# A change to a kernel

A Trainium2 kernel in raw Bass. Each change is traced through the code before it is run; then its result is given, and at the end why.

## The inputs

From the reference program:

~~~python
kernel_name = 'mk_gps_d2_gnn_r8_799b79'
~~~

The reference program's inputs, by name, type and shape:

~~~text
x: float32 [1250, 1024]
src: int32 [21250]
dst: int32 [21250]
L0_gnn_W: float32 [1024, 1024]
L0_gnn_b: float32 [1024]
L0_mix_Wq: float32 [1024, 1024]
L0_mix_bq: float32 [1024]
L0_mix_Wk: float32 [1024, 1024]
L0_mix_bk: float32 [1024]
L0_mix_Wv: float32 [1024, 1024]
L0_mix_bv: float32 [1024]
L0_mix_Wo: float32 [1024, 1024]
L0_mix_bo: float32 [1024]
L0_mix_projection: float32 [16, 256, 64]
L0_ffn_router_gate: float32 [1024, 8]
L0_ffn_gate_w: float32 [8, 1024, 512]
L0_ffn_up_w: float32 [8, 1024, 512]
L0_ffn_down_w: float32 [8, 512, 1024]
L1_gnn_W_self0: float32 [1024, 1024]
L1_gnn_W_neigh0: float32 [1024, 1024]
L1_gnn_b0: float32 [1024]
L1_gnn_W_self1: float32 [1024, 1024]
L1_gnn_W_neigh1: float32 [1024, 1024]
L1_gnn_b1: float32 [1024]
L1_mix_Wq: float32 [1024, 1024]
L1_mix_bq: float32 [1024]
L1_mix_Wk: float32 [1024, 1024]
L1_mix_bk: float32 [1024]
L1_mix_Wv: float32 [1024, 1024]
L1_mix_bv: float32 [1024]
L1_mix_Wo: float32 [1024, 1024]
L1_mix_bo: float32 [1024]
L1_mix_P: float32 [16, 64, 64]
L1_ffn_w12: float32 [8, 512, 1024]
L1_ffn_w3: float32 [8, 1024, 256]
L1_ffn_gate_w: float32 [8, 1024]
~~~

## The kernel

This version passes the check below. Parts that the changes do not touch are left out, as marked.

~~~python
from contextlib import ExitStack
import concourse.bass as bass
from concourse import mybir
F32 = mybir.dt.float32
F32R = mybir.dt.float32r
I32 = mybir.dt.int32
U32 = mybir.dt.uint32
ALU = mybir.AluOpType
ACT = mybir.ActivationFunctionType
AX = mybir.AxisListType.X
P = 128
T = 1250
# ... lines 13 to 16 left out
KD = D // P
HALF = 512
QC = 256
NQ = D // QC
NH, HD = 16, 64
F0 = 256
# ... lines 23 to 28 left out
CH = [(0, 418), (418, 416), (834, 416)]
AC = 250
UNIT = 2048
# ... lines 32 to 44 left out
B1 = 0
B2 = B1 + 161 * 64
KVO = B2 + NT * D
PTO = KVO + NH * 2 * P
B3 = PTO + KD * F0
ARENA = B3 + NT * D
class Arena:
    def __init__(self, buffers):
        self.buffers = buffers
    def __getitem__(self, index):
        parts, cols = index
        start, t = [x for x in self.buffers if x[0] <= cols.start][-1]
        return t[parts, cols.start - start:cols.stop - start]
class Chain:
    def __init__(self, eng, sem):
        self.eng, self.sem, self.n = eng, sem, 0
# ... lines 61 to 64 left out
    def sync(self):
        self.eng.wait_ge(self.sem, self.n)
class Bank:
    def __init__(self, tensor, full, free, size=3):
        self.t, self.full, self.free, self.size, self.n = tensor, full, free, size, 0
    def take(self, pe):
        if self.n >= self.size:
            pe.wait_ge(self.free, self.n - self.size + 1)
        self.n += 1
        return self.t[:, (self.n - 1) % self.size, :]
    def read(self, eng):
        eng.wait_ge(self.full, self.n + 1)
        self.n += 1
        return self.t[:, (self.n - 1) % self.size, :]
# ... lines 79 to 84 left out
def build(nc, A, out):
    ctx = ExitStack()
    with ctx:
        def sb(name, shape, dt=F32):
            return ctx.enter_context(nc.sbuf_tensor(name, shape, dt))
        def sem(name):
            return ctx.enter_context(nc.semaphore(name))
        def dram(name, shape, dt=F32):
            return nc.dram_tensor(name, shape, dt).ap()
        with nc.sbuf_tensor("b1", [P, B2 - B1], F32) as b1, nc.sbuf_tensor("b2", [P, B3 - B2], F32) as b2:
            pass
        FR = Arena([(B1, sb("b1_split", [P, B2 - B1], F32R)), (B2, sb("b2_split", [P, B3 - B2], F32R))])
        F = Arena([(B1, b1), (B2, b2), (B3, sb("b3", [P, ARENA - B3]))])
        WS = sb("WS", [P, 2, UNIT])
        with nc.sbuf_tensor("WH_plain", [P, 2, 2 * UNIT], F32) as WHF:
            pass
        WH = sb("WH", [P, 2, 2 * UNIT], F32R)
        RB = sb("RB", [P, 4, HALF])
        BI = sb("BI", [P, 2, QC])
        ident = sb("ident", [P, P])
        ones = sb("ones", [P, P])
        low = sb("low", [P, P])
        up = sb("up", [P, P])
        ecnt = sb("ecnt", [P, GROUPS])
        eidx = sb("eidx", [P, GROUPS], I32)
        dcol = sb("dcol", [P, NT])
        dinv = sb("dinv", [P, NT])
        gate_sb = sb("gate_sb", [P, KD, E])
        bcol = sb("bcol", [P, 2, KD])
        hs8 = sb("hs8", [P, 8])
        nr8 = sb("nr8", [P, 8])
        wk = sb("wk", [P, 2, NT])
        gidx = sb("gidx", [P, 2, NT], I32)
        tok = sb("tok", [P, NT])
        rowno = sb("rowno", [P, P])
        tile0 = [sb("tile0_0", [P, E * 4 + 1]), sb("tile0_1", [P, BLK * 2 + 1])]
        dmaxf = sb("dmaxf", [P, 1])
        dmax = sb("dmax", [P, 1], I32)
        dumpc = sb("dumpc", [P, 1])
        tidx = sb("tidx", [P, 34], I32)
# ... lines 125 to 130 stand in the diff
        at_d = dram("at_d", [TABLE, 1])
        xn_d = dram("xn_d", [T, D])
        x2_d = dram("x2_d", [T, D])
        xm_d = dram("xm_d", [T, D])
        xs_d = dram("xs_d", [T, D])
        hs_d = dram("hs_d", [T, D])
        key_d = dram("key_d", [GROUPS, P])
        deg_d = dram("deg_d", [1, T])
        y_d = [dram("y0_d", [E * CAPR, D]), dram("y1_d", [BLK * 256, D])]
        rbf = RB[:, :, :].rearrange("p a b -> p (a b)")
        def rows(at, t=F):
            return t[0:R, at:at + NT * D].rearrange("p (i d) -> p i d", d=D)
        def cols(at, t=F):
            return t[:, at:at + KD * T].rearrange("p (k t) -> p k t", t=T)
        def split_ring(g):
            first_q, after_q = mark["q_pieces"]
            at = (B1 if first_q <= g < after_q else KVO) + (g % 4) * 2 * PIECE
# ... lines 148 to 150 left out
        def row_pieces(at):
            return [cols(at)[:, 4 * kh:4 * kh + 4, i * R:(i + 1) * R]
                    for q in range(NQ) for i in range(NT) for kh in range(2)]
        def col_pieces(at):
            return [cols(at)[:, 2 * kq:2 * kq + 2, c * AC:(c + 1) * AC]
                    for q in range(NQ) for c in range(T // AC) for kq in range(4)]
        def pair(at, q, b):
            return rows(at)[:, 2 * b:2 * b + 2, q * QC:(q + 1) * QC]
        def dpair(t, q, b):
            return t[2 * b * R:2 * (b + 1) * R, q * QC:(q + 1) * QC].rearrange("(t p) n -> p t n", p=R)
        def two(ap):
            return ap.rearrange("p (t n) -> p t n", t=2)
        KV = F[:, KVO:PTO].rearrange("p (h f d) -> p h f d", h=NH, f=2)
        PT = F[:, PTO:B3].rearrange("p (k f) -> p k f", f=F0)
        proj = [half[:, pr * 2 * F0:(pr + 1) * 2 * F0] for half in (F[:, PTO:B3], WHF[:, 1, 0:UNIT])
# ... lines 166 to 171 stand in the diff
            return PA if step % 2 == 0 else PS[:, 0:2, :]
        def kv_acc(pr):
            return PA if pr % 2 == 0 else PS[:, 0:2, :]
        kvbd = PT[:, :, P:2 * P]
        pbd = PT[:, :, 0:P]
        gcn_b = F[:, PTO:PTO + D]
        degs = F[:, PTO:PTO + T]
        v_heads = F[0:R, B1:B2].rearrange("p (n d) -> p n d", d=HD)
# ... lines 180 to 183 left out
        def key_rows(c):
            return F[:, B3 + (c % 2) * EQC * P:B3 + (c % 2 + 1) * EQC * P]
# ... lines 186 to 201 left out
        def ffn_shape(layer):
            return ((E, 4, CAPR // 4, 512, B1), (BLK, 2, P, 256, B3))[layer]
# ... lines 204 to 232 left out
        def y_slot(layer, n):
            s = n % YRING[layer]
            if layer == 1:
                at = B3 + s * D
            elif s >= 4:
                return rbf[0:R, (s - 4) * D:(s - 3) * D]
            elif n < 12:
                at = B1 + (6 + s) * D
            else:
                at = (PTO, PTO + D, B1 + 8 * D, B1 + 9 * D)[s]
            return F[0:R, at:at + D]
        v_full, v_free = sem("v_full"), sem("v_free")
# ... lines 245 to 249 left out
        dv, pl, ac = sem("dve_step"), sem("pool_step"), sem("act_step")
# ... lines 251 to 258 left out
                                                      ("edges_in", "small_in", "pt_in", "gate_in", "rg1_in"))
        gcn_b_in, p1_in = sem("gcn_b_in"), sem("p1_in")
        consts = sem("consts")
        key_ready = sem("key_ready")
        eidx_ready, zero_ready, table_zero, scattered = (sem(n) for n in
                                                         ("eidx_ready", "zero_ready", "table_zero", "scattered"))
        ln_var, ln_std, xn_ready = (sem(n) for n in ("ln_var", "ln_std", "xn_ready"))
        xn_st = [sem(f"xn_st{i}") for i in range(NB)]
# ... lines 267 to 275 stand in the diff
        deg_stored, dg_in, dg_sqrt = sem("deg_stored"), sem("dg_in"), sem("dg_sqrt")
        dmax_ready = sem("dmax_ready")
        rt_full = sem("rt_full")
        sm_in, sm_exp, route_ready = (sem(n) for n in ("sm_in", "sm_exp", "route_ready"))
        gates_ready, nsel_ready = sem("gates_ready"), sem("nsel_ready")
        hot_ready = sem("hot_ready")
        xe_full = [sem("xe_full0"), sem("xe_full1")]
        th_done, hh_done, hl_done = sem("th_done"), sem("hh_done"), sem("hl_done")
# ... lines 284 to 291 left out
        mark = {"q_pieces": (0, 0)}
# ... lines 293 to 301 left out
        def _(pe):
            v, s = Bank(PV, v_full, v_free), Bank(PS, s_full, s_free)
# ... lines 304 to 322 left out
            def piece_used(mm, ends_bank):
                if ends_bank:
                    mm.then_inc(v_full, 1)
                    xs_end.append((v_full, v.n))
                else:
                    mm.then_inc(xs_used, 1)
# ... lines 329 to 334 left out
            def turn_tile(row):
                for k0 in (0, 4):
                    bank = s.take(pe)
                    for k in range(4):
                        mm = pe.transpose(bank[:, k * R:(k + 1) * R], row[:, (k0 + k) * P:(k0 + k + 1) * P],
                                          ident[0:R, 0:R])
                    mm.then_inc(s_full, 1)
# ... lines 342 to 346 left out
            def route_pair(layer, b):
# ... lines 348 to 350 left out
                for t in range(2):
                    i = 2 * b + t
                    for k in range(KD):
                        mm = pe.matmul(PA[0:R, 0, i * E:(i + 1) * E], xn_cols(layer, b)[:, k, t * R:(t + 1) * R],
                                       gate_sb[:, k, :], start=(k == 0), stop=(k == KD - 1))
                if b == NB - 1:
                    mm.then_inc(rt_full, 1)
            def linear_rows(name, bias=True, lead=None, between=None):
                mark[name] = v.n
                for q in range(NQ):
# ... lines 361 to 363 left out
                    for b in range(NB):
# ... lines 365 to 370 left out
                        for t in range(2):
                            for kh in range(2):
                                x = [h.rearrange("p (k t) -> p k t", k=4) for h in piece()]
                                for k in range(4):
                                    mm = three(bank[0:R, t, :], [h[:, k, :] for h in x],
# ... lines 376 to 383 left out
            def linear_cols():
                for q in range(NQ):
                    u = unit("split")
                    w = [h.rearrange("p (k n) -> p k n", k=KD) for h in unit_parts(u)]
                    for c in range(T // AC):
                        bank = v.take(pe)
                        for kq in range(4):
                            x = [h.rearrange("p (k t) -> p k t", k=2) for h in piece()]
                            for k2 in range(2):
                                k = 2 * kq + k2
                                for m in range(2):
                                    mm = three(bank[:, m * AC:(m + 1) * AC],
# ... lines 396 to 410 left out
            def neighbours_cols(parts, base, dt):
                for c in range(T // AC):
                    u = unit("counts")
                    at = count_rows(u).bitcast(dt)
                    for f in range(KD):
# ... lines 416 to 418 left out
                        for j in range(NT):
                            for a, part in enumerate(parts):
                                mm = pe.matmul(bank[:, 0:AC], part[:, j, f * P:(f + 1) * P].bitcast(dt), at[:, j, :],
                                               start=(j + a == 0), stop=(j + a == NT))
                        mm.then_inc(v_full, 1)
                    u.end = (v_full, v.n)
            def row_tokens(layer):
# ... lines 426 to 428 left out
                for n in range(2 * NT):
                    if n % HOTS == 0:
                        pe.wait_ge(hot_ready, (layer * 2 * NT + n) // HOTS + 1)
                    mm = pe.matmul(bank[0:r, 0:blocks * tiles], at_row[:, n, :], at_tile[:, n, :],
                                   start=(n == 0), stop=(n == 2 * NT - 1))
                mm.then_inc(v_full, 1)
                mark["rows", layer] = v.n
            def experts(layer):
# ... lines 437 to 440 left out
                def turn_bank(b, k):
# ... lines 442 to 445 left out
                    for t in range(tiles):
                        mm = pe.transpose(bank[:, t * r:(t + 1) * r], xe[0:r, t, k * P:(k + 1) * P],
                                          ident[0:r, 0:r])
                    mm.then_inc(t_full, 1)
                    if k == KD - 1:
                        gather_end[layer, b] = (t_full, tr.n)
                def project(b, mh, which, full):
# ... lines 453 to 457 left out
                    for m in range(2):
                        bank = ring.take(pe)
                        for k in range(KD):
                            mm = three(bank[:, 0:wid], [h[:, k, m * P:(m + 1) * P] for h in w],
                                       [xeT[:, a, k, 0:wid] for a in range(2)], k == 0, k == KD - 1)
                        mm.then_inc(ring.full, 1)
# ... lines 464 to 472 left out
                def down(b, full):
                    pe.wait_ge(hl_done, hidden_base + mt * (b + 1))
                    dcols = UNIT // mt
                    for nd in range(D // dcols):
                        u = unit("split")
                        w = [h.rearrange("p (k n) -> p k n", k=mt) for h in unit_parts(u)]
                        for t in range(tiles):
                            for n0 in range(0, dcols, HALF):
# ... lines 481 to 483 left out
                                for k in range(mt if t < full else 1):
                                    if t >= full:
                                        mm = pe.matmul(bank[0:r, :], hT[:, 0, 0, 0:r], w[0][:, 0, n0:n0 + HALF],
                                                       start=True, stop=True)
                                        continue
                                    mm = three(bank[0:r, :], [hT[:, a, k, t * r:(t + 1) * r] for a in range(2)],
                                               [h[:, k, n0:n0 + HALF] for h in w], k == 0, k == mt - 1)
                                mm.then_inc(ring.full, 1)
# ... lines 492 to 501 left out
                def sized(b, step):
                    if layer == 1:
                        step(tiles)
                        return
                    before = (v.n, s.n, tr.n), (units[:], places[:], staged[:]), dict(count), dict(y_at)
                    with pe.If(chosen[b] < (tiles - 1) * r + 1):
                        step(tiles - 1)
# ... lines 509 to 513 left out
                    with pe.Else():
                        step(tiles)
# ... lines 516 to 539 left out
            linear_rows("v0", lead=lambda b: lead_norm(b, 0, rows(B3)))
            def turn_heads(n):
                pe.wait_ge(qn_done, n + 1)
                bank = s.take(pe)
                for kk in range(2):
                    for t in range(2):
                        mm = pe.transpose(bank[:, (2 * kk + t) * R:(2 * kk + t + 1) * R],
                                          RB[0:R, n % 2, t * QC + kk * P:t * QC + (kk + 1) * P], ident[0:R, 0:R])
                mm.then_inc(s_full, 1)
# ... lines 549 to 556 left out
            for n in range(KD * NT + 2):
                if n < KD * NT:
                    pr, i = divmod(n, NT)
                    if n == KD // 2 * NT:
                        pe.wait_ge(pt_in, 32)
                    pe.matmul(v.take(pe)[0:R, :], cols(B3)[:, pr, i * R:(i + 1) * R], proj[pr],
                              start=True, stop=True).then_inc(v_full, 1)
                if n >= 2:
                    m = n - 2
                    pr, i = divmod(m, NT)
                    pe.wait_ge(v_free, mark["kp"] + m + 1)
                    if i == 0 and pr >= 2:
                        pe.wait_ge(kv_free, 2 * (pr - 1))
                    for hh in range(2):
                        at = i * NH + 2 * pr + hh
                        for f in range(2):
                            mm = pe.matmul(kv_acc(pr)[:, hh, f * P:(f + 1) * P].rearrange("p (c d) -> p c d", c=2),
                                           RB[0:R, m % 4, hh * F0 + f * P:hh * F0 + (f + 1) * P],
                                           v_heads[:, at:161:160 - at, :],
                                           start=(i == 0 and f == 0), stop=(i == NT - 1),
                                           skip_group_check=True)
                    mm.then_inc(kp_used, 1)
            pe.wait_ge(kv_free, NH)
            mark["q_pieces"] = (count["piece"], count["piece"] + NQ * NPIECE)
            linear_rows("q", between=lambda n: turn_heads(NQ * NB + n - 2) if n >= 2 else None)
# ... lines 582 to 618 stand in the diff
            mark["xl_gcn"] = count["piece"]
            for c in range(T // AC):
                u = unit("counts")
                at = count_rows(u).bitcast(F32)
                bank = v.take(pe)
                for j in range(NT):
                    mm = pe.matmul(bank[:, 0:AC], ones[0:R, :], at[:, j, :], start=(j == 0), stop=(j == NT - 1))
                mm.then_inc(v_full, 1)
                u.end = (v_full, v.n)
            pe.wait_ge(v_free, v.n)
            for g in range(3):
                bank = v.take(pe)
                for q in range(min(4, NT - 4 * g)):
                    i = 4 * g + q
                    mm = pe.transpose(bank[0:R, q * P:(q + 1) * P], rbf[:, i * R:(i + 1) * R], ident[:, :])
                mm.then_inc(v_full, 1)
            def neighbours_rows(dt):
                for c in range(T // AC):
                    u = unit("counts")
                    at = count_rows(u).bitcast(dt)
                    for half in range(2):
                        if c == 0:
                            pe.wait_ge(rl_done, NT * (1 + half))
                        for t in range(2):
                            bank = v.take(pe)
                            for j in range(NT):
                                for a, part in enumerate((rows(B2, FR), rows(B1, FR))):
                                    mm = pe.matmul(bank[0:R, :], at[:, j, t * R:(t + 1) * R],
                                                   part[:, j, half * HALF:(half + 1) * HALF].bitcast(dt),
                                                   start=(j + a == 0), stop=(j + a == NT))
                            mm.then_inc(v_full, 1)
                    u.end = (v_full, v.n)
# ... lines 651 to 661 left out
            for a in range(3):
                for g in range(3):
                    bank = v.take(pe)
                    for q in range(min(4, NT - 4 * g)):
                        mm = pe.transpose(bank[0:E, q * R:(q + 1) * R], gts[:, a, 4 * g + q, :], ident[0:R, 0:R])
                    mm.then_inc(v_full, 1)
            pe.matmul(v.take(pe)[0:R, 0:2 * NT * E], ones[0:R, 0:R],
                      rbf[0:R, 1024 + NT * E:1024 + 3 * NT * E], start=True, stop=True).then_inc(v_full, 1)
            pe.wait_ge(v_free, v.n)
            gT = F[:, B2:B2 + 3 * T].rearrange("p (a t) -> p a t", t=T)
            for n in range(2 * NT):
                k, i = divmod(n, NT)
                for c0 in range(0, T, HALF):
                    cn = min(HALF, T - c0)
                    pe.matmul(v.take(pe)[0:R, 0:cn], gT[:, 1 + k, i * R:(i + 1) * R], gT[:, 0, c0:c0 + cn],
                              start=True, stop=True).then_inc(v_full, 1)
            row_tokens(0)
            experts(0)
            linear_rows("v1", lead=lambda b: lead_norm(b, 2 * NT, rows(B1)))
            pe.wait_ge(small_in, 32)
            linear_cols()
            pe.wait_ge(v_free, v.n)
            pe.wait_ge(p1_in, 16)
            mark["kp1"] = v.n
            for n in range(2 * NT + 2):
                if n < 2 * NT:
                    i, half = divmod(n, 2)
                    bank = v.take(pe)
                    for q in range(4):
                        pr = 4 * half + q
                        mm = pe.matmul(bank[0:R, q * P:(q + 1) * P], cols(B3)[:, pr, i * R:(i + 1) * R],
                                       pbd[:, pr, :], start=True, stop=True)
                    mm.then_inc(v_full, 1)
                if n >= 2:
                    m = n - 2
                    i, half = divmod(m, 2)
                    pe.wait_ge(v_free, mark["kp1"] + m + 1)
                    for q in range(4):
                        pr = 4 * half + q
                        mm = pe.matmul(PA[:, half, q * P:(q + 1) * P], RB[0:R, m % 4, q * P:(q + 1) * P],
                                       rows(B1)[:, i, pr * P:(pr + 1) * P], start=(i == 0 and q == 0),
                                       stop=(i == NT - 1), skip_group_check=True)
                    mm.then_inc(kp_used, 1)
            linear_cols()
            pe.wait_ge(v_free, v.n)
            pe.wait_ge(kvbd_ready, NH)
            mark["qp1"] = v.n
            for n in range(3 * KD + 2):
                if n < 3 * KD:
                    pr, c = divmod(n, 3)
                    c0, cn = CH[c]
                    pe.matmul(v.take(pe)[:, 0:cn], pbd[:, pr, :], cols(B3)[:, pr, c0:c0 + cn],
                              start=True, stop=True).then_inc(v_full, 1)
                if n >= 2:
                    m = n - 2
                    pr, c = divmod(m, 3)
                    pe.wait_ge(v_free, mark["qp1"] + m + 1)
# ... lines 719 to 754 left out
            pe.matmul(bank[0:R, P:P + NT * E], ones[0:R, 0:R], osum, start=True, stop=True).then_inc(v_full, 1)
# ... lines 756 to 759 left out
        def _(sp):
# ... lines 761 to 780 left out
            def bias(vec, q):
                n = n_bias[0]
                n_bias[0] += 1
                if n >= 2:
                    sp.wait_ge(v_free, bias_end[n - 2])
# ... lines 786 to 811 left out
            for q in range(NQ):
                square(A["L0_mix_Wk"], q)
                bias(A["L0_mix_bk"], q)
                if q == 2:
                    sp.wait_ge(eidx_ready, 2)
                    sp.dma_start(F[:, PTO:B3], A["L0_mix_projection"][:, 0:UNIT]).then_inc(pt_in, 16)
# ... lines 818 to 835 left out
            sp.wait_ge(v_full, mark["deg"])
# ... lines 837 to 898 left out
        def _(pool):
# ... lines 900 to 924 left out
            for c in range(-(-GROUPS // EQC)):
                if c < 2:
                    pool.wait_ge(v_full, mark["v0"] + (3, NB)[c])
# ... lines 928 to 948 left out
            pool.memset(F[:, B2:B2 + 3 * T], 0.0).then_inc(gz_ready, 1)
            for layer in range(2):
                blocks, tiles, r, _, _ = ffn_shape(layer)
                pool.wait_ge(v_free, mark["rows", layer])
# ... lines 953 to 987 left out
        def _(act):
# ... lines 989 to 1002 left out
            def hi_pieces(views, lead=None, extra=None):
                for j, src in enumerate(views):
# ... lines 1005 to 1013 left out
                    act.copy(hi, src).then_inc(xh_done, 1)
# ... lines 1015 to 1021 left out
            def turned_tile(i, k0):
                act.copy(cols(B2)[:, k0:k0 + 4, i * R:(i + 1) * R],
                         s.read(act)[:, 0:4 * R].rearrange("p (k t) -> p k t", t=R)).then_inc(s_free, 1)
# ... lines 1025 to 1061 left out
            def square(g):
                n = g % (NQ * NB)
                act.wait_ge(v_free, mark["k0" if g < NQ * NB else "q"] + n + 1)
# ... lines 1065 to 1068 left out
            def turned_heads(n):
                q, b = divmod(n, NB)
                act.copy(cols(B3)[:, 2 * q:2 * q + 2, 2 * b * R:2 * (b + 1) * R],
                         s.read(act)[:, 0:4 * R].rearrange("p (k t) -> p k t", k=2)).then_inc(s_free, 1)
            def split_rows(scale=None):
                for half in range(2):
                    hc = slice(half * HALF, (half + 1) * HALF)
                    for i in range(NT):
                        if scale is None:
                            act.copy(rows(B2, FR)[:, i, hc], rows(B1)[:, i, hc]).then_inc(rh_done, 1)
# ... lines 1079 to 1085 left out
            def routed_pair(layer, b):
                for t in range(2):
                    for k0 in (0, 4):
                        act.copy(xn_cols(layer, b)[:, k0:k0 + 4, t * R:(t + 1) * R],
                                 s.read(act)[:, 0:4 * R].rearrange("p (k t) -> p k t", t=R)).then_inc(s_free, 1)
            def experts(layer):
# ... lines 1092 to 1095 left out
                def turned_bank(b, k):
# ... lines 1097 to 1099 left out
                    act.copy(ffn_xeT(layer, b)[:, 0, k, :], PA[:, n % 2, 0:wid]).then_inc(th_done, 1)
# ... lines 1101 to 1110 left out
                def gate(b, mh):
                    next_unit()
                    for m in range(2):
# ... lines 1114 to 1117 left out
                        act.activation(RB[:, n % 4, 0:wid], s.read(act)[:, 0:wid], ACT.Silu).then_inc(s_free, 1)
                        next_block(b, mh, 0, m)
                def up_(b, mh):
                    next_unit()
                    for m in range(2):
                        n = n_hid[0]
                        n_hid[0] += 1
                        act.wait_ge(v_free, up_at[layer, b * mt + 2 * mh + m])
                        act.copy(hT[:, 0, 2 * mh + m, :], RB[:, n % 4, 0:wid]).then_inc(hh_done, 1)
                        next_block(b, mh, 1, m)
                def results(b):
                    npiece = tiles * D // HALF
                    for p in range(npiece):
# ... lines 1131 to 1137 left out
                        act.copy(ffn_y(layer, j % 4)[0:r, :], s.read(act)[0:r, :]).then_inc(s_free, 1)
                        for jj, pp, done in ((j - 1, p - 1, v_free), (j, p, s_free)):
                            nd, t = divmod(pp, tiles) if layer == 0 else (pp % 2, pp // 2)
                            act.wait_ge(done, y_at[jj])
# ... lines 1142 to 1189 left out
            for h in range(NH):
                if h % 2 == 0:
                    act.wait_ge(kp_used, NT * (h // 2 + 1))
                kvp = kv_acc(h // 2)[:, h % 2, 0:2 * P].rearrange("p (f c d) -> p f c d", f=2, c=2)
                dst = KV[:, h, :, :].rearrange("p f (c d) -> p f c d", c=2)
                if h % 2 == 0:
                    act.copy(dst, kvp).then_inc(kv_free, 1)
                else:
# ... lines 1198 to 1223 stand in the diff
                next_unit()
            act.wait_ge(v_free, mark["deg"] + 5)
            act.dma_start(deg_d, rbf[0:1, 0:T]).then_inc(deg_stored, 16)
            act.wait_ge(dg_in, 1)
            act.activation(dinv[0:R, :], dcol[0:R, :], ACT.Sqrt).then_inc(dg_sqrt, 1)
            act.wait_ge(xl_done, mark["xl_gcn"])
            act.wait_ge(dg_in, 2)
# ... lines 1231 to 1242 left out
            def store_x2(j):
# ... lines 1244 to 1247 left out
                spread(act, x2_d[2 * g * R:2 * (g + 1) * R, :].rearrange("(t p) d -> p t d", p=R),
                       rows(B3)[:, 2 * g:2 * g + 2, :], x2_stored)
            def lead_x2(b):
                if b and b + 1 < NB:
                    ln_sqrt(b + 1)
                store_xn(rows(B1), b, 2 * NT)
# ... lines 1254 to 1259 left out
            for m in range(3 * KD):
                pr, c = divmod(m, 3)
                c0, cn = CH[c]
                act.copy(cols(B1)[:, pr, c0:c0 + cn], s.read(act)[:, 0:cn]).then_inc(s_free, 1)
# ... lines 1264 to 1267 left out
            linear_residual(B1, x2_d, store=(xm_d, xm_stored))
            def store_own(m):
                act.wait_ge(v_free, mark["ws0"] + m + 1)
                spread(act, dpair(hs_d, *divmod(m, NB)), two(RB[0:R, m % 4, :]), hs_st[m % 4])
# ... lines 1272 to 1283 left out
            act.wait_ge(v_free, mark["agg1"])
            for q in range(4):
                act.wait_ge(hs_st[q], BOTH * NQ * NB // 4)
            linear_residual(B3, hs_d)
# ... lines 1288 to 1293 left out
            act.wait_ge(v_free, mark["agg2"])
# ... lines 1295 to 1314 left out
        def _(ve):
# ... lines 1316 to 1349 left out
            def bias(m):
# ... lines 1351 to 1354 left out
            def emptied(ins):
                ins.then_inc(v_free, 1)
            def bank2():
                return two(v.read(ve))[0:R, :, :]
            def ln_group(g, x, xn):
# ... lines 1360 to 1373 left out
                for t in range(2):
                    ve.tensor_scalar(xn(2 * g + t), x(2 * g + t), mv[:, t, 0:1], rstd[:, t:t + 1],
                                     ALU.subtract, ALU.mult).then_inc(xn_ready, 1)
# ... lines 1377 to 1390 left out
            def add_residual(at, with_bias, relu=False):
                def evac(m):
# ... lines 1393 to 1396 left out
                    if with_bias:
                        bi = bias(m)
                        emptied(ve.tensor_tensor(o, bank2(), bi, ALU.add))
                        ve.wait_ge(v_free, v.n)
                        ve.wait_ge(res_full[m % 4], BOTH * (n // 4 + 1))
                        ve.tensor_tensor(o, o, piece, ALU.add).then_inc(res_used, 1)
                    else:
                        ve.wait_ge(res_full[m % 4], BOTH * (n // 4 + 1))
                        emptied(ve.tensor_tensor(o, bank2(), piece, ALU.add))
                        ve.wait_ge(v_free, v.n)
# ... lines 1407 to 1414 left out
            def split_rows(scale=None):
                for half in range(2):
                    hc = slice(half * HALF, (half + 1) * HALF)
                    for i in range(NT):
                        n_rows[0] += 1
                        ve.wait_ge(rh_done, n_rows[0])
                        if scale is None:
                            ins = ve.tensor_tensor(rows(B1, FR)[:, i, hc], rows(B1)[:, i, hc],
                                                   rows(B2, FR)[:, i, hc].bitcast(F32), ALU.subtract)
                        else:
                            ins = ve.scalar_tensor_tensor(out=rows(B1, FR)[:, i, hc], in0=rows(B1)[:, i, hc],
# ... lines 1426 to 1519 left out
            def combine(layer, res, g):
                for n in range(4 * g, 4 * g + 4):
# ... lines 1522 to 1525 left out
                    ve.scalar_tensor_tensor(out=res[:, i, :], in0=y_slot(layer, n),
                                            scalar=wk[0:R, k, i:i + 1], in1=res[:, i, :],
                                            op0=ALU.mult, op1=ALU.add).then_inc(yg_used, 1)
# ... lines 1529 to 1557 left out
            def edges(j):
                if j == 4:
# ... lines 1560 to 1567 left out
                    ve.scalar_tensor_tensor(out=keyt[:, 0:2 * P], in0=keyt[:, 0:2 * P], scalar=float(T), in1=keyt1,
                                            op0=ALU.mult, op1=ALU.add).then_inc(key_ready, 1)
                    d(ve.scalar_tensor_tensor(out=keyf, in0=srcc, scalar=float(T), in1=keyf, op0=ALU.mult,
                                              op1=ALU.add))
                    d(ve.tensor_scalar(later, low[:, :], LATE, 1.0, ALU.mult, ALU.add))
                for m in range(edge_batches(j), edge_batches(j + 1)):
# ... lines 1574 to 1581 left out
                    for q in range(4):
                        g = 4 * m + q
                        ins = ve.scalar_tensor_tensor(out=eqs[:, q, :],
                                                      in0=key_rows(c)[:, (g - c * EQC) * P:(g - c * EQC + 1) * P],
                                                      scalar=keyf[:, g:g + 1], in1=later, op0=ALU.is_equal,
                                                      op1=ALU.mult, accum_out=ecnt[:, g:g + 1])
# ... lines 1588 to 1591 left out
            def evac_v(m):
                bi = bias(m)
                emptied(ve.tensor_tensor(pair(B1, *divmod(m, NB)), bank2(), bi, ALU.add))
# ... lines 1595 to 1602 left out
            ve.tensor_tensor(ecnt[:, :], ecnt[:, :], first, ALU.mult).then_inc(eidx_ready, 1)
            d(ve.scalar_tensor_tensor(out=srcc, in0=keyf, scalar=dumpc[:, 0:1], in1=first,
                                      op0=ALU.subtract, op1=ALU.mult))
            d.sync()
            ve.tensor_scalar(eidx[:, :], srcc, dumpc[:, 0:1], None, ALU.add).then_inc(eidx_ready, 1)
            def heads_bias(g):
                n = g % (NQ * NB)
                bi = bias(n)
                if n >= 2:
                    ve.wait_ge(s_full, mark["k_s"] + g - 1)
                emptied(ve.tensor_tensor(two(RB[0:R, n % 2, :]), bank2(), bi, ALU.add))
            def heads_sums(g):
                ve.wait_ge(sq_done, g + 1)
                ve.tensor_reduce(hs8[0:R, :], RB[0:R, 2 + g % 2, :].rearrange("p (h e) -> p h e", e=HD), AX, ALU.add)\
                  .then_inc(ss_done, 1)
            def heads_scaled(g):
                t8 = RB[0:R, g % 2, :].rearrange("p (h e) -> p h e", e=HD)
# ... lines 1620 to 1624 left out
                ve.tensor_tensor(t8, t8, nr8[0:R, :].unsqueeze(2).to_broadcast([R, 8, HD]), ALU.mult)\
# ... lines 1626 to 1640 left out
                heads_scaled(g + last)
            ve.wait_ge(table_zero, 16 * NZERO)
            head_pieces(0)
            for n in range(KD * NT):
                if n >= 4:
                    ve.wait_ge(kp_used, n - 3)
                emptied(ve.tensor_scalar(RB[0:R, n % 4, :], v.read(ve)[0:R, :], 0.0, 0.1, ALU.max, ALU.add))
            head_pieces(NQ * NB)
# ... lines 1649 to 1673 stand in the diff
                emptied(ve.tensor_copy(pair(B1, *divmod(m, NB)), bank2()))
            lo_pieces(row_pieces(B2), evac_h)
            for c in range(T // AC):
                next_unit()
                emptied(ve.tensor_copy(rbf[:, c * AC:(c + 1) * AC], v.read(ve)[:, 0:AC]))
            for g in range(3):
                nq = min(4, NT - 4 * g)
                emptied(ve.tensor_copy(dcol[0:R, 4 * g:4 * g + nq],
                                       v.read(ve)[0:R, 0:nq * P].rearrange("p (q c) -> p q c", c=P)[:, :, 0]))
            ve.wait_ge(v_free, v.n)
# ... lines 1684 to 1695 left out
            for c in range(T // AC):
                next_unit()
                for half in range(2):
                    hc = slice(half * HALF, (half + 1) * HALF)
                    for i in (2 * c, 2 * c + 1):
                        t = RB[0:R, n % 2, :]
                        n += 1
                        emptied(ve.tensor_tensor(t, v.read(ve)[0:R, :], rows(B2, FR)[:, i, hc].bitcast(F32),
                                                 ALU.add))
                        ve.wait_ge(v_free, v.n)
                        d(ve.tensor_tensor(t, t, rows(B1, FR)[:, i, hc].bitcast(F32), ALU.add))
                        d.sync()
                        d(ve.scalar_tensor_tensor(out=t, in0=t, scalar=dinv[0:R, i:i + 1], in1=gcn_b[0:R, hc],
                                                  op0=ALU.mult, op1=ALU.add))
                        d.sync()
                        d(ve.scalar_tensor_tensor(out=rows(B3)[:, i, hc], in0=t, scalar=0.0, in1=rows(B3)[:, i, hc],
# ... lines 1712 to 1715 left out
            pr = sm("pr", NT * E, 608).rearrange("p (i e) -> p i e", e=E)
# ... lines 1717 to 1726 left out
            d(ve.tensor_tensor(pr, lg, z.unsqueeze(2).to_broadcast([R, NT, E]), ALU.mult))
            d.sync()
            mx, ek = top2(pr)
# ... lines 1730 to 1736 left out
            for k in range(2):
                d(ve.tensor_tensor(wk[0:R, k, :], mx[:, :, k], z, ALU.mult))
                onehots(gts[:, 1 + k, :, :], ek, k)
            d.sync()
            d(ve.tensor_tensor(gts[:, 0, :, :], gts[:, 1, :, :],
                               wk[0:R, 0, :].unsqueeze(2).to_broadcast([R, NT, E]), ALU.mult))
            d(ve.tensor_tensor(pr, gts[:, 2, :, :], wk[0:R, 1, :].unsqueeze(2).to_broadcast([R, NT, E]), ALU.mult))
            d.sync()
            ve.tensor_tensor(gts[:, 0, :, :], gts[:, 0, :, :], pr, ALU.add).then_inc(gates_ready, 1)
            gT = F[0:E, B2:B2 + 3 * T].rearrange("p (a t) -> p a t", t=T)
            ve.wait_ge(gz_ready, 1)
            for a in range(3):
                for g in range(3):
                    w = min(4, NT - 4 * g) * R
                    emptied(ve.tensor_copy(gT[:, a, 4 * g * R:4 * g * R + w], v.read(ve)[0:E, 0:w]))
# ... lines 1752 to 1754 left out
            ve.wait_ge(v_free, v.n)
# ... lines 1756 to 1761 left out
            for n in range(2 * NT):
                k, i = divmod(n, NT)
                for c0 in range(0, T, HALF):
                    cn = min(HALF, T - c0)
                    ve.wait_ge(v_free, v.n)
# ... lines 1767 to 1787 left out
            ve.wait_ge(v_free, v.n)
# ... lines 1789 to 1803 left out
            ve.tensor_tensor(gidx[0:R, :, :], slot, keep, ALU.mult).then_inc(route_ready, 1)
# ... lines 1805 to 1833 left out
            for n in range(2 * NT):
                if n >= 4:
                    ve.wait_ge(kp_used, KD * NT + n - 3)
                emptied(ve.tensor_scalar(RB[0:R, n % 4, :], v.read(ve)[0:R, :], 0.0, 0.125, ALU.max, ALU.mult))
            ve.wait_ge(kp_used, KD * NT + 2 * NT)
            d.sync()
            for half in range(2):
                for q in range(4):
                    for hh in range(2):
                        b = slice(64 * hh, 64 * hh + 64)
                        ve.tensor_copy(kvbd[b, 4 * half + q, 64 * hh:64 * hh + 64],
                                       PA[b, half, q * P + 64 * hh:q * P + 64 * hh + 64]).then_inc(kvbd_ready, 1)
            lo_pieces(col_pieces(B2), heads_cols(1))
            for n in range(3 * KD):
                cn = CH[n % 3][1]
# ... lines 1849 to 1916 left out
            ve.wait_ge(v_free, v.n)
# ... lines 1918 to 2004 left out
~~~

## The check

Each version is built for the chip and then run in the instruction-level simulator with its race detector on. The run must end, and the outputs must be finite and agree with the reference within bounds. A version can fail by a data race, a semaphore race, a deadlock, NaN or inf, wrong values, a read of memory that it has not written, or a refusal by the build. The simulator fills memory that was never written with NaN and refuses most reads of bytes that still belong to an earlier tile. The race detector takes semaphore waits and drains, with what follows from them, as order. Queue order serves between TensorE's matmuls and transposes, except in the row-tile case below; on another engine it does not order a compute instruction's write after an earlier compute instruction's read, whatever the distance. It also counts as data races, when nothing orders them, two engines on one PSUM bank and 32-partition quadrant, reads included; two matmuls from different row tiles of one tiling mode into one bank and quadrant; and two Pool instructions in which different Q7 cores both read or both write the same 16 partitions, the cores being counted from each operand's start partition. A wait on an engine's compute instruction covers its earlier compute instructions. Most reads of SBUF or PSUM bytes last written under another tensor's name are refused, padding included.

## Change 1, to the kernel above

~~~diff
--- before.py
+++ after.py
@@ -125,6 +125,7 @@
         nsel = sb("nsel", [P, E], I32)
         eblk = sb("eblk", [P, BLK + 1], I32)
         iot8 = sb("iot8", [P, E])
+        tenths = sb("tenths", [P, 2, 2])
         PV = ctx.enter_context(nc.psum_tensor("PV", [P, 3, HALF], F32))
         PS = ctx.enter_context(nc.psum_tensor("PS", [P, 3, HALF], F32))
         PA = ctx.enter_context(nc.psum_tensor("PA", [P, 2, HALF], F32))
@@ -166,6 +167,8 @@
                 for pr in range(KD // 2)]
         def q_feats(n):
             return RB[:, n % 6, :] if n % 6 < 4 else WHF[:, 1, UNIT + (n % 6 - 4) * HALF:UNIT + (n % 6 - 3) * HALF]
+        def qf_bank(k):
+            return PV[:, k, :] if k < 3 else PS[:, 2, :]
         def q_norm(step):
             return WHF[:, 1, UNIT + (2 + step % 2) * HALF:UNIT + (3 + step % 2) * HALF]
         def q_acc(step):
@@ -267,9 +270,8 @@
         xn_rt = [sem(f"xn_rt{i}") for i in range(NB)]
         ones_col = sem("ones_col")
         sq_done, ss_done, nrm_done, qn_done = (sem(n) for n in ("sq_done", "ss_done", "nrm_done", "qn_done"))
-        qa_full, qa_free, qa_done, gz_ready = (sem(n) for n in ("qa_full", "qa_free", "qa_done", "gz_ready"))
-        kp_used, kv_free, qp_used, acc_free, den_done = (
-            sem(n) for n in ("kp_used", "kv_free", "qp_used", "acc_free", "den_done"))
+        qf_full, qf_done, tenths_ready, gz_ready = (sem(n) for n in ("qf_full", "qf_done", "tenths_ready", "gz_ready"))
+        kp_used, kv_free, qp_used, acc_free = (sem(n) for n in ("kp_used", "kv_free", "qp_used", "acc_free"))
         res_full = [sem(f"res_full{i}") for i in range(4)]
         res_used = sem("res_used")
         hs_st = [sem(f"hs_st{i}") for i in range(4)]
@@ -582,37 +584,39 @@
             turn_heads(2 * NQ * NB - 2)
             turn_heads(2 * NQ * NB - 1)
             pe.wait_ge(s_free, s.n)
-            mark["qp"] = v.n
-            for n in range(NH * 6 + 4):
-                if n < NH * 6:
-                    step, hh, f = n // 4, n // 2 % 2, n % 2
-                    pr, c = divmod(step, 3)
+            for n in range(KD * 3 + 1):
+                if n < KD * 3:
+                    pr, c = divmod(n, 3)
                     c0, cn = CH[c]
-                    if n == NH * 3:
+                    if n == KD // 2 * 3:
                         pe.wait_ge(pt_in, 48)
-                    if f == 0:
-                        bank, done = v.take(pe), v_full
-                    else:
-                        if n >= 2:
-                            pe.wait_ge(qa_free, n // 2)
-                        bank, done = PS[:, 2, :], qa_full
-                    at = hh * F0 + f * P
-                    pe.matmul(bank[:, 0:cn], proj[pr][:, at:at + P], cols(B3)[:, pr, c0:c0 + cn],
-                              start=True, stop=True).then_inc(done, 1)
-                if n >= 4:
-                    m = n - 4
-                    step, hh, f = m // 4, m // 2 % 2, m % 2
-                    pr, c = divmod(step, 3)
+                    for f in range(2):
+                        if n >= 1:
+                            pe.wait_ge(qf_done, 4 * (n - 1) + 2 * (f + 1))
+                        for hh in range(2):
+                            head, at = slice(hh * HD, (hh + 1) * HD), hh * F0 + f * P
+                            pe.matmul(qf_bank(2 * f + hh)[:, 0:cn], proj[pr][head, at:at + P],
+                                      cols(B3)[head, pr, c0:c0 + cn], start=True, stop=True).then_inc(qf_full, 1)
+                if n >= 1:
+                    m = n - 1
+                    pr, c = divmod(m, 3)
                     cn = CH[c][1]
-                    if f == 0:
-                        pe.wait_ge(v_free, mark["qp"] + m // 2 + 1)
-                    else:
-                        pe.wait_ge(qa_done, m // 2 + 1)
-                    if m % 4 == 0 and step >= 2:
-                        pe.wait_ge(acc_free, 2 * (step - 1))
-                    pe.matmul(q_acc(step)[:, hh, 0:cn], KV[:, 2 * pr + hh, f, :], q_feats(m)[:, 0:cn],
-                              start=(f == 0), stop=(f == 1)).then_inc(qp_used, 1)
-            pe.wait_ge(acc_free, NH * 3)
+                    if m == 0:
+                        pe.wait_ge(tenths_ready, 6)
+                    if m >= 2:
+                        pe.wait_ge(acc_free, m - 1)
+                    for f in range(2):
+                        pe.wait_ge(qf_done, 4 * m + 2 * (f + 1))
+                        for part in range(2):
+                            for hh in range(2):
+                                at = (part + hh) % 2 * HD
+                                mm = pe.matmul(q_acc(m)[hh * HD:(hh + 1) * HD, part, 0:cn + 1],
+                                               KV[:, 2 * pr + hh, f, at:at + HD],
+                                               q_feats(4 * m + 2 * f + hh)[:, 0:cn + 1],
+                                               start=(f == 0), stop=(f == 1))
+                                if part == 1:
+                                    mm.then_inc(qp_used, 1)
+            pe.wait_ge(acc_free, KD * 3)
             linear_rows("wo0")
             linear_rows("gcn", bias=False)
             mark["deg"] = v.n
@@ -1198,26 +1202,15 @@
                     act.copy(dst[:, :, 1, :], kvp[:, :, 0, :]).then_inc(ac, 1)
                     act.copy(dst[:, :, 0, :], kvp[:, :, 1, :]).then_inc(kv_free, 1)
             head_pieces(NQ * NB)
-            def normalisers(step):
-                cn = CH[step % 3][1]
-                act.wait_ge(qp_used, 4 * (step + 1))
-                if step >= 2:
-                    act.wait_ge(acc_free, 2 * (step - 1))
-                act.copy(q_norm(step)[0:64, 0:cn], q_acc(step)[64:128, 0, 0:cn]).then_inc(den_done, 1)
-                act.copy(q_norm(step)[64:128, 0:cn], q_acc(step)[0:64, 1, 0:cn]).then_inc(den_done, 1)
-            for n in range(1, NH * 6, 2):
-                cn = CH[n // 4 % 3][1]
-                q = q_feats(n)[:, 0:cn]
-                if n >= 6:
-                    act.wait_ge(qp_used, n - 5)
-                act.wait_ge(qa_full, n // 2 + 1)
-                act.activation(q, PS[:, 2, 0:cn], ACT.Relu).then_inc(qa_free, 1)
-                act.wait_ge(qa_free, n // 2 + 1)
-                act.activation(q, q, ACT.Copy, bias=0.1).then_inc(qa_done, 1)
-                if n >= 7 and n % 4 == 3:
-                    normalisers((n - 7) // 4)
-            normalisers(3 * KD - 1)
-            act.wait_ge(acc_free, NH * 3)
+            for n in range(KD * 3):
+                cn = CH[n % 3][1]
+                for k in range(4):
+                    if k % 2 == 0:
+                        act.wait_ge(qf_full, 4 * n + k + 2)
+                        if 4 * n + k >= 6:
+                            act.wait_ge(qp_used, 4 * n + k - 4)
+                    act.activation(q_feats(4 * n + k)[:, 1:cn + 1], qf_bank(k)[:, 0:cn], ACT.Relu).then_inc(qf_done, 1)
+            act.wait_ge(acc_free, KD * 3)
             linear_residual(B1, A["x"])
             hi_pieces(row_pieces(B2))
             for c in range(T // AC):
@@ -1649,25 +1642,27 @@
             def attend(step):
                 pr, c = divmod(step, 3)
                 c0, cn = CH[c]
-                rd = q_norm(step)[:, 0:cn]
-                ve.wait_ge(den_done, 2 * (step + 1))
-                d(ve.tensor_scalar(rd, rd, 1e-6, None, ALU.max))
+                acc, rd = q_acc(step), q_norm(step)[:, 0:cn]
+                ve.wait_ge(qp_used, 4 * (step + 1))
+                tenth = tenths[:, pr % 2, :]
+                if c == 0:
+                    if pr >= 2:
+                        ve.wait_ge(acc_free, step - 3)
+                    d(ve.tensor_copy(tenth, acc[:, :, 0]))
+                    d.sync()
+                d(ve.tensor_scalar(rd, acc[:, 1, 1:cn + 1], tenth[:, 1:2], 1e-6, ALU.add, ALU.max))
                 d.sync()
                 d(ve.reciprocal(rd, rd))
                 d.sync()
-                for hh in range(2):
-                    b = slice(64 * hh, 64 * hh + 64)
-                    ve.tensor_tensor(cols(B1)[b, pr, c0:c0 + cn], q_acc(step)[b, hh, 0:cn], rd[b, :], ALU.mult)\
-                      .then_inc(acc_free, 1)
-            for n in range(0, NH * 6, 2):
-                cn = CH[n // 4 % 3][1]
-                if n >= 6:
-                    ve.wait_ge(qp_used, n - 5)
-                emptied(ve.tensor_scalar(q_feats(n)[:, 0:cn], v.read(ve)[:, 0:cn], 0.0, 0.1, ALU.max, ALU.add))
-                if n >= 6 and n % 4 == 2:
-                    attend((n - 6) // 4)
-            attend(3 * KD - 1)
-            ve.wait_ge(acc_free, NH * 3)
+                ve.scalar_tensor_tensor(out=cols(B1)[:, pr, c0:c0 + cn], in0=acc[:, 0, 1:cn + 1],
+                                        scalar=tenth[:, 0:1], in1=rd, op0=ALU.add, op1=ALU.mult)\
+                    .then_inc(acc_free, 1)
+            ve.wait_ge(qf_full, 2)
+            for k in range(6):
+                ve.memset(q_feats(k)[:, 0:1], 0.1).then_inc(tenths_ready, 1)
+            for step in range(KD * 3):
+                attend(step)
+            ve.wait_ge(acc_free, KD * 3)
             lo_pieces(row_pieces(B1), add_residual(B3, True))
             residual_done()
             def evac_h(m):
~~~

### Trace

1. The diff, in order.
- `tenths = sb("tenths", [P, 2, 2])`: new SBUF tensor, 16 bytes per partition.
- `qf_bank(k)`: names PV banks 0, 1, 2 and PS bank 2.
- Semaphores: `qa_full`, `qa_free`, `qa_done`, `den_done` go; `qf_full`, `qf_done`, `tenths_ready` come.
- PE: the layer-0 query loop becomes 24 steps. K=64 feature matmuls go to `qf_bank`; K=128, M=64 accumulations go to `q_acc` (PA or PS 0:2) with `cn+1` columns. `mark["qp"]` and the 48 `v.take` calls go.
- ACT: only Relu, into columns 1 to cn of `q_feats`; the denominator copies go.
- DVE: `attend` reads PSUM directly and uses `tenths`; six memsets of 0.1; 48 `v.read` calls go.

2. Space. Large tensors: arena 36928*4 = 147712, WS 16384, WH 32768, RB 8192, BI 2048, five [P,P] tensors 2560, in all 209664 bytes. The limit is about 212992 by the Trainium skill (SBUF). The rest depends on `GROUPS`, `E` and `BLK`, whose lines are left out, so the total cannot be formed. Growth is 16 bytes plus any padding.

3. Feature matmul. `proj[pr][head, at:at+P]` is [64,128], and `cols(B3)[head, pr, c0:c0+cn]` is [64,cn]; both start at partition 0 or 64, and the output starts at 0. The Trainium skill (TensorE) allows row starts 0/32/64/96. Do the dropped rows matter? The old product over 128 partitions must give one head's features from a pair of heads, so the other head's rows have to be zero in that column block. The input data are not printed, but the old output format makes sense only that way.

4. Row tiles. hh=0 writes `qf_bank(0)` and `qf_bank(2)`, which are PV0 and PV2. hh=1 writes `qf_bank(1)` and `qf_bank(3)`, which are PV1 and PS2. No bank receives both row tiles. Before n=0, are the PV banks drained? `turn_heads(39)` waits `qn_done` >= 40, and that DVE instruction follows the last `heads_bias`. PS2 is drained by `pe.wait_ge(s_free, s.n)`.

5. Reuse of feature banks. For n=1, f=0, PE waits `qf_done` >= 2, meaning banks 0 and 1 of n=0 are read; f=1 waits 4. At n=23 the waits are 90 and 92. ACT may still read PV2 and PS2 while PE writes PV0 and PV1; these are different banks. ACT waits `qf_full` >= 4n+2 before k=0,1 and 4n+4 before k=2,3, matching PE's order 2f+hh. The gap closes.

6. Feature slots, six of them. Feature j is 4m+2f+hh. The part=1 matmul of feature j raises `qp_used` to j+1, after both part=0 matmuls. ACT writing 4n+k and 4n+k+1 needs features up to 4n+k-5 consumed, a count of 4n+k-4, exactly the wait. n=1,k=0: slots 4 and 5 are fresh. n=1,k=2: slots 0 and 1, wait 2. n=12,k=0: wait 44. n=23,k=2: wait 90. First use of RB and WHF: `qf_full` >= 2 comes after PE's transposes and all q matmuls, since MATMULs complete in program order.

7. Column 0. The DVE memsets `q_feats(k)[:, 0:1]` for k 0 to 5 follow `qf_full` >= 2. ACT writes 1:cn+1 only, so the bytes are disjoint. PE reads 0:cn+1 after `tenths_ready` >= 6 and `qf_done` >= 4m+2(f+1). With cn=418 the read is 0:419, all written, within 512; WHF slots 4 and 5 were also written under `WH_plain`. Could anything erase column 0 later? In this phase `q_norm` starts at UNIT+1024, beyond slot 5's end, and the projection stays in 0:UNIT. Column 0 survives.

8. Accumulation placement. For even heads KV holds numerator then denominator; odd heads are swapped by `dst[:, :, 1, :], kvp[:, :, 0, :]`. `at = (part + hh) % 2 * HD` gives part 0: hh=0 at 0, hh=1 at 64, both numerators. Part 1: 64 and 0, both denominators. Output partitions are hh*64 onward, so both heads align. This replaces ACT's cross-half copies.

9. Written bits. In one bank, hh=0 covers quadrants 0 and 1, hh=1 quadrants 2 and 3. The Trainium skill (PSUM) gives `first_mm` the effect of clearing the bank only on written quadrants, so hh=1's start leaves hh=0 alone. f=1 then adds in both. Both are K=128, one row tile, so queue order holds. A builder's view of two open groups on different quadrants is not printed, and the rule itself allows them.

10. Accumulator reuse. PE at m=2 waits `acc_free` >= 1, so step 0 has been read; m=23 waits 22, covering steps 0 to 21. PA at m=0 is free by `kv_free` >= NH, and PS 0:2 at m=1 by the `s_free` wait. DVE waits `qp_used` >= 4(step+1), all eight matmuls of the step. DVE's banks never meet those PE is then writing.

11. DVE's own write after read. `rd` of step s was read at s-2; `qp_used` >= 4(s+1) implies PE passed `acc_free` >= s-1, which includes step s-2. `tenth` at pr=2, c=0 (step 6) replaces pr=0's, last read at step 2; the wait `acc_free` >= 3 covers steps 0 to 2. At pr=7, step 21 waits 18, covering step 17, the last of pr=5. Its read after write is closed by `d.sync()`, as are `rd`'s two.

12. Operands and values. `tensor_copy(tenth, acc[:, :, 0])` is [128,2] on both sides. `scalar_tensor_tensor` has one PSUM tensor input, an SBUF tensor and an SBUF scalar, all from partition 0. Column 0 gives the sum over both f of 0.1*KV; adding it to KV times relu equals KV times (relu+0.1). It is taken anew for each pr, and the 1e-6 clamp follows the addition. Values agree.

13. Deadlock? PE iteration 1 needs `qf_done` 4 (no `qp_used` wait in ACT n=0) and `tenths_ready` 6 (needs only `qf_full` 2). Iteration 2 needs `qf_done` 8, so `qp_used` 2, issued in iteration 1. Iteration n+1 needs ACT n, whose last wait 4n-2 lies below the 4n reached in iteration n. At iteration 3, m=2 needs `acc_free` 1, whose DVE step needs `qp_used` 4. Last: `acc_free` reaches 24 = KD*3, as all three engines expect. No cycle.

14. Counters afterwards. Both PE and DVE drop 48 trips of `v`, and 48 is a multiple of 3, so even the slots stay aligned. `qp_used` still ends at 96, but `acc_free` now ends at 24 instead of 48. Would another waiter want 48, or `mark["qp"]`? All printed ones are changed; the gcn_b load is in lines left out. `pt_in` >= 48 now sits at n=12, which is pr=4, the first projection in WHF. PE's last `qf_done` wait is 96 and DVE's final read precedes `acc_free` 24, so `linear_rows("wo0")`, the residual loads into RB and the WH rewrites come later.

15. Weighing. No printed line yields a fault. The riskiest new access is PE's reading of column 0 beside ACT's Relu writes, closed by `pe.wait_ge(tenths_ready, 6)` and the disjoint 1:cn+1 range. Next is the reuse of `tenths`, closed by `ve.wait_ge(acc_free, step - 3)`. What remains is an unseen waiter on the halved `acc_free` and the unformed space total. The forecast is a pass.

Verdict before the run: it passes the check (chance of passing: 85 in 100).

### Result

The version passed the check. It also gave the right result on a Trainium2 chip.

## Why change 1 passed

A near version failed with a data race:

~~~text
RaceCondition: Single-core race (core 0)
WRITE(tenths) without proper synchronization with prior op READ(tenths) which is DVE instruction #813, but this WRITE is only synchronized with DVE instructions through #812.
[cut]
~~~

From that version to this one:

~~~diff
--- before.py
+++ after.py
@@ -126,5 +126,5 @@
         eblk = sb("eblk", [P, BLK + 1], I32)
         iot8 = sb("iot8", [P, E])
-        tenths = sb("tenths", [P, 2])
+        tenths = sb("tenths", [P, 2, 2])
         PV = ctx.enter_context(nc.psum_tensor("PV", [P, 3, HALF], F32))
         PS = ctx.enter_context(nc.psum_tensor("PS", [P, 3, HALF], F32))
@@ -1645,13 +1645,16 @@
                 acc, rd = q_acc(step), q_norm(step)[:, 0:cn]
                 ve.wait_ge(qp_used, 4 * (step + 1))
+                tenth = tenths[:, pr % 2, :]
                 if c == 0:
-                    d(ve.tensor_copy(tenths[:, :], acc[:, :, 0]))
+                    if pr >= 2:
+                        ve.wait_ge(acc_free, step - 3)
+                    d(ve.tensor_copy(tenth, acc[:, :, 0]))
                     d.sync()
-                d(ve.tensor_scalar(rd, acc[:, 1, 1:cn + 1], tenths[:, 1:2], 1e-6, ALU.add, ALU.max))
+                d(ve.tensor_scalar(rd, acc[:, 1, 1:cn + 1], tenth[:, 1:2], 1e-6, ALU.add, ALU.max))
                 d.sync()
                 d(ve.reciprocal(rd, rd))
                 d.sync()
                 ve.scalar_tensor_tensor(out=cols(B1)[:, pr, c0:c0 + cn], in0=acc[:, 0, 1:cn + 1],
-                                        scalar=tenths[:, 0:1], in1=rd, op0=ALU.add, op1=ALU.mult)\
+                                        scalar=tenth[:, 0:1], in1=rd, op0=ALU.add, op1=ALU.mult)\
                     .then_inc(acc_free, 1)
             ve.wait_ge(qf_full, 2)
~~~

The easiest place to break was `tenths`. Each pair's column-0 sums are written at `c == 0`. They are read until the `scalar_tensor_tensor` of `c == 2`, which comes after that step's last `d.sync()`, so that `d.sync()` does not cover it.

The near version had one copy. At step 3 it overwrote what step 2's last instruction reads. The wait at the head of that step, `ve.wait_ge(qp_used, 4 * (step + 1))`, implies through PE's `acc_free` >= m-1 that steps up to step-2 are done, not step-1; the last `d.sync()` of the previous step reaches only its reciprocal. The message fits: the write is synchronized through #812 while the read is #813. These are likely the reciprocal and the `scalar_tensor_tensor` of the previous step, since the ids are not mapped to lines.

Here `tenths[:, pr % 2, :]` alternates. The write at step 3·pr replaces a copy last read at step-4, and `ve.wait_ge(acc_free, step - 3)` covers steps 0 to step-4: step 6 waits 3, step 21 waits 18. The `qp_used` chain already reaches step-2, so the second copy is likely what matters most; a version without the explicit wait was not run.

The deciding rule comes from the check's text: outside TensorE, queue order does not order a compute instruction's write after an earlier compute instruction's read.

The trace in hindsight. The forecast was right. Step 11 decided it: it found the last reader of each `tenth` copy and matched it to `acc_free`, with 3 at step 6 and 18 at step 21, both recounted. Step 15 ranked this access second, behind column 0, though the near version broke on `tenths`. Step 3 inferred zero rows in the projection without seeing the data; step 2 could not form the space total; step 9 left the builder's view of two open groups open; step 14 left unseen waiters on `acc_free` open. The simulator pass settles these for this version: it built, ran to the end and gave right values, and the chip result was right too.

To carry over. When a small SBUF value is rewritten on VectorE every few steps, find its last reader and check that a wait reaches that very instruction; a chain through another engine may stop one step short, and a second copy moves the last reader back within its reach.
